# Rescheduling the GCN megakernel: fourteen narrow steps and one wide one, seven raw chunks, a new place for the late chunks' turn and project, a new order and d-row path in the last step

A Trainium2 kernel in raw Bass, reviewed for correctness before it was run.

## The reference

~~~python
import numpy as np
import jax
import jax.numpy as jnp
def _softmax(x, axis=-1):
    return jax.nn.softmax(x, axis=axis)
def _gelu(x):
    return jax.nn.gelu(x, approximate=True)
def _silu(x):
    return jax.nn.silu(x)
def _sigmoid(x):
    return jax.nn.sigmoid(x)
def _layernorm(x, axis=-1, eps=1e-05):
    m = jnp.mean(x, axis=axis, keepdims=True)
    v = jnp.var(x, axis=axis, keepdims=True)
    return (x - m) / jnp.sqrt(v + eps)
def _scatter_add(tgt, idx, src, axis=0):
    return tgt.at[idx].add(src)
def _segment_sum(src, seg, n):
    return jax.ops.segment_sum(src, seg, n)
kernel_name = 'mk_adj_preln_d1_adj_r2_1dba7e'
def setup_inputs(seed: int=0):
    np.random.seed(seed)
    _w = jnp.asarray
    def _rec_inputs():
        import jax
        import jax.numpy as jnp
        _gk = jax.random.key(seed)
        x = -0.0002928 + 1 * jax.random.normal(jax.random.fold_in(_gk, 1), (4096, 256), jnp.float32)
        _a = jax.random.bernoulli(jax.random.fold_in(_gk, 2), 0.000488281, (4096, 4096))
        _a = jnp.logical_or(_a, jnp.swapaxes(_a, -1, -2))
        _a = jnp.logical_or(_a, jnp.eye(4096, dtype=bool))
        _af = _a.astype(jnp.float32)
        _af = _af * jax.random.uniform(jax.random.fold_in(_gk, 3), (4096, 4096), jnp.float32, 0.05, 1)
        adj = _af
        return (x, adj)
    x, adj = _rec_inputs()
    def _L0_gnn_setup():
        import jax, jax.numpy as jnp
        import numpy as np
        N = 4096
        DIN = 256
        DOUT = 256
        key = jax.random.key(seed)
        k1, k2, k3 = jax.random.split(key, 3)
        x = jax.random.normal(k1, (N, DIN), dtype=jnp.float32)
        adj = jax.random.uniform(k2, (N, N), dtype=jnp.float32)
        W = jax.random.normal(k3, (DIN, DOUT), dtype=jnp.float32) * (1.0 / np.sqrt(DIN))
        b = jnp.zeros((DOUT,), dtype=jnp.float32)
        return {'x': x, 'adj': adj, 'W': W, 'b': b}
    _L0_gnn_all = _L0_gnn_setup()
    _L0_gnn_in = {k: v for k, v in _L0_gnn_all.items() if k in ('W', 'b')}
    del _L0_gnn_all
    return {'x': x, 'adj': adj, 'L0_gnn_W': _L0_gnn_in['W'], 'L0_gnn_b': _L0_gnn_in['b']}
def reference(x, adj, L0_gnn_W, L0_gnn_b):
    import jax
    import jax.numpy as jnp
    def _L0_gnn_ref(x, adj, W, b):
        import jax, jax.numpy as jnp
        import numpy as np
        N = 4096
        DIN = 256
        DOUT = 256
        rowsum = adj.sum(axis=1)
        d_inv_sqrt = jnp.where(rowsum > 0, rowsum ** (-0.5), 0.0)
        normalized_adj = d_inv_sqrt[:, None] * adj * d_inv_sqrt[None, :]
        support = normalized_adj @ x
        out = support @ W + b
        return jax.nn.relu(out)
    h = jnp.maximum(_layernorm(x, axis=-1), 0.0)
    x = x + _L0_gnn_ref(h, adj, L0_gnn_W, L0_gnn_b)
    return x
_drawn_inputs = setup_inputs
def setup_inputs(seed=0):
    import zlib
    import numpy as np
    out = dict(_drawn_inputs(seed))
    spreads = {'L0_gnn_b': (0.0, 0.1)}
    factors = {}
    for name, (base, spread) in spreads.items():
        noise = np.random.default_rng([zlib.crc32(name.encode()), seed]).standard_normal(out[name].shape)
        drawn = base * np.exp(spread * noise) if base else spread * noise
        out[name] = jnp.asarray(drawn.astype(out[name].dtype))
    for name, factor in factors.items():
        out[name] = (out[name] * factor).astype(out[name].dtype)
    return out
~~~

## The kernel before

This version passed the check below.

~~~python
from contextlib import ExitStack
import numpy as np
import concourse.bass as bass
from concourse import mybir
ALU = mybir.AluOpType
ACT = mybir.ActivationFunctionType
F32 = mybir.dt.float32
F32R = mybir.dt.float32r
P = 128
DMA = 16
EPS = 1e-5
TINY = float(np.finfo(np.float32).tiny)
PW = 512
BW = PW // P
SLOT = 4
WIDTHS = [2, 2, 2, 2, 2, 2, 4, 4, 4, 4, 4]
NP = 8
NB = 32
STEPS = len(WIDTHS)
LAST = STEPS - 1
FIRST = [sum(WIDTHS[:k]) for k in range(STEPS)]
NARROW = [w == 2 for w in WIDTHS]
RAW = 3
AHEAD = 5
HELD = 2
def chunk_of(k):
    c = k - 1
    return c if AHEAD <= c < NP else None
def panel_order(k):
    return list(range(HELD, NP)) + list(range(HELD)) if k == LAST else list(range(NP))
def slot_table():
    table = []
    for k, width in enumerate(WIDTHS):
        n = SLOT // width
        order = panel_order(k)
        for q in range(NP // n):
            table.append((k, q, order[q * n:(q + 1) * n]))
    return table
SLOTS = slot_table()
BASE = [next(g for g, slot in enumerate(SLOTS) if slot[0] == k) for k in range(STEPS)]
def nat_table():
    spread = {(2, 4): (2, 2, 0, 0), (2, 8): (2, 3, 3, 0), (4, 8): (1, 2, 1, 1, 1, 1, 1, 0)}
    table, m = [], 2 * WIDTHS[0]
    for k in range(LAST):
        for count in spread[WIDTHS[k], 2 * WIDTHS[k + 1]]:
            table.append(range(m, m + count))
            m += count
    return table + [range(0)] * (len(SLOTS) - len(table))
NATS = nat_table()
def scale_slots():
    table = {}
    for g, (k, q, _) in enumerate(SLOTS):
        for m in NATS[g]:
            if m % 2 and m // 2 >= RAW * BW:
                last = BASE[k + 1] - 1
                table.setdefault(min(g + 2, last), []).append(m // 2)
    return table
MADE = scale_slots()
def slot_done(g):
    k, q, panels = SLOTS[g]
    return NP * k + (q + 1) * len(panels) if g >= 0 else 0
def pieces(g):
    return sum(2 if NARROW[k] else 1 for k, _, _ in SLOTS[:g + 1]) if g >= 0 else 0
def at_least(eng, sem, value):
    if value > 0:
        eng.wait_ge(sem, value)
def build(nc, x, x_t, adj, adj_t, w, b, out):
    N, D = adj.shape[0], w.shape[0]
    FD = D // P
    HALF = N // 2
    LN = 3
    LA = 4
    RING = 3
    ROT = 2
    LX = 3
    adj_rows = adj.rearrange("(j p) (c k) -> j c p k", p=P, k=HALF)
    with ExitStack() as ctx:
        def sb(name, shape, dt=F32):
            return ctx.enter_context(nc.sbuf_tensor(name, shape, dt))
        def ps(name, shape):
            return ctx.enter_context(nc.psum_tensor(name, shape, F32))
        def sem(name):
            return ctx.enter_context(nc.semaphore(name))
        w_sb = sb("w_sb", [P, FD, D])
        b_sb = sb("b_sb", [P, FD])
        ident = sb("ident", [P, P])
        minus_half = sb("minus_half", [P, BW])
        stats = sb("stats", [P, NB, 6])
        mean2 = sb("mean2", [P, BW])
        mean_dif = sb("mean_dif", [P, BW])
        mean_dif2 = sb("mean_dif2", [P, BW])
        m2 = sb("m2", [P, BW])
        m2_eps = sb("m2_eps", [P, BW])
        var = sb("var", [P, BW])
        minus_mean = sb("minus_mean", [P, NB])
        rstd = sb("rstd", [P, NB])
        part = sb("part", [P, NB, 2])
        row_sum = sb("row_sum", [P, NB])
        row_safe = sb("row_safe", [P, NB])
        row_pos = sb("row_pos", [P, NB])
        row_pow = sb("row_pow", [P, NB])
        d = sb("d", [P, NB])
        s = sb("s", [P, NB])
        G = sb("G", [P, NB, 2, D], F32R)
        acc = sb("acc", [P, NP - HELD, FD, PW])
        nat = [sb(f"nat{e}", [P, HALF]) for e in range(LN)]
        at = [sb(f"at{e}", [P, SLOT, PW]) for e in range(LA)]
        hi = [sb(f"hi{e}", [P, SLOT, PW], F32R) for e in range(RING)]
        lo = [sb(f"lo{e}", [P, SLOT, PW], F32R) for e in range(RING)]
        turned = [sb(f"turned{e}", [P, BW * D]) for e in range(2)]
        def hT(c):
            return turned[c % 2][:, :].rearrange("p (f r) -> p f r", r=PW)
        def hW(c):
            return turned[c % 2][:, :].rearrange("p (t f) -> p t f", f=D)
        def h(c):
            if c == AHEAD - 1:
                flat = acc[:, NP - HELD - 1, :, :].rearrange("p f r -> p (f r)")
            elif c < AHEAD:
                e = c % 2
                flat = at[2 + c // 2][:, 2 * e:2 * e + 2, :].rearrange("p a k -> p (a k)")
            else:
                flat = turned[c % 2][:, :]
            return flat.rearrange("p (t f) -> p t f", f=D)
        def d_row(pos):
            r = pos // 2
            start = (r % 2) * 2 * PW + (pos % 2) * PW
            return nat[r // 2][:, start:start + PW]
        def d_rows(r):
            return nat[r // 2][:, (r % 2) * 2 * PW:(r % 2 + 1) * 2 * PW].rearrange("p (a k) -> p a k", k=PW)
        def d_wide(pos, t):
            start = (pos % 2) * PW + t * P
            return turned[0][:, start:start + P]
        def x_out(pos):
            e = pos % LX
            flat = nat[2][:, e * BW * D:(e + 1) * BW * D] if e < 2 else turned[1][:, :]
            return flat.rearrange("p (f r) -> p f r", r=PW)
        def total(pos):
            return acc[:, pos % (NP - HELD), :, :]
        held = [ps(f"held{e}", [P, FD, PW]) for e in range(HELD)]
        moved = [ps(f"moved{e}", [P, FD, PW]) for e in range(ROT)]
        x_landed = [sem(f"x_landed{e}") for e in range(AHEAD)]
        w_landed = sem("w_landed")
        b_landed = sem("b_landed")
        nat_landed = [sem(f"nat_landed{e}") for e in range(LN)]
        at_landed = [sem(f"at_landed{e}") for e in range(LA)]
        x_out_landed = [sem(f"x_out_landed{e}") for e in range(LX)]
        consts_made = sem("consts_made")
        stats_made = sem("stats_made")
        mean_ready = sem("mean_ready")
        rstd_ready = sem("rstd_ready")
        h_ready = sem("h_ready")
        h_turned = sem("h_turned")
        hT_ready = sem("hT_ready")
        hW_done = sem("hW_done")
        hW_ready = sem("hW_ready")
        raw_hi_made = sem("raw_hi_made")
        raw_ready = sem("raw_ready")
        nat_summed = sem("nat_summed")
        s_ready = sem("s_ready")
        G_hi_made = sem("G_hi_made")
        G_ready = sem("G_ready")
        hi_ready = sem("hi_ready")
        lo_ready = sem("lo_ready")
        panel_done = sem("panel_done")
        half_done = sem("half_done")
        taken = sem("taken")
        d_wide_ready = sem("d_wide_ready")
        d_turned = sem("d_turned")
        d_row_ready = sem("d_row_ready")
        scaled = sem("scaled")
        rectified = sem("rectified")
        out_ready = sem("out_ready")
        stored = [sem(f"stored{e}") for e in range(LX)]
        pool_step = sem("pool_step")
        uses = {}
        over = [None] * ROT
        def use(key, pair, signal, count):
            uses[key] = (pair, over[pair])
            over[pair] = (signal, count)
        for c in range(AHEAD):
            use(("turn", c), c % ROT, hT_ready, c + 1)
        gathered = 0
        for k in range(STEPS):
            for pos, i in enumerate(panel_order(k)):
                if i >= HELD:
                    use(("panel", k, i), gathered % ROT, taken, gathered + 1)
                    gathered += 1
                c = chunk_of(k)
                if c is not None and pos == 5:
                    use(("turn", c), gathered % ROT, hT_ready, c + 1)
                if c is not None and pos == 6:
                    use(("project", c), gathered % ROT, hW_ready, c - RAW + 1)
                if k == LAST and pos % 2 == 0:
                    use(("d_row", pos // 2), gathered % ROT, d_row_ready, pos // 2 + 1)
        def pair_of(key):
            return moved[uses[key][0]]
        def chunk_product(c):
            return held[c % 2] if c < AHEAD else pair_of(("project", c))
        def G_count(j):
            return j - RAW * BW + 1
        block = ctx.enter_context(nc.Block())
        @block.sync
        def _(sp):
            def load_x(c):
                if c >= AHEAD:
                    sp.wait_ge(G_ready, G_count(BW * (c - 1) - 1))
                sp.dma_start(h(c), x[c]).then_inc(x_landed[c % AHEAD], DMA)
            def load_nat(m):
                at_least(sp, nat_summed, m - LN + 1)
                sp.dma_start(nat[m % LN][:, :], adj_rows[m // 2, m % 2]).then_inc(nat_landed[m % LN], DMA)
            def load_slot(g):
                if g in (2, 3):
                    sp.wait_ge(h_turned, 2 * (g - 1))
                at_least(sp, lo_ready, pieces(g - LA))
                sp.dma_start(at[g % LA][:, :, :], adj_t[g]).then_inc(at_landed[g % LA], DMA)
            load_x(0)
            load_x(1)
            sp.dma_start(w_sb[:, :, :], w.rearrange("(f p) n -> p f n", p=P)).then_inc(w_landed, DMA)
            load_x(2)
            load_x(3)
            for m in range(2 * WIDTHS[0]):
                load_nat(m)
                if m == 1:
                    load_x(4)
            load_slot(0)
            load_slot(1)
            sp.dma_start(b_sb[:, :], b).then_inc(b_landed, DMA)
            order = panel_order(LAST)
            for g, (k, q, _) in enumerate(SLOTS):
                if k == LAST and q == 1:
                    sp.wait_ge(nat_summed, 2 * NB)
                    sp.wait_ge(G_ready, G_count(NB - 1))
                    for pos in range(LX):
                        sp.dma_start(x_out(pos), x_t[order[pos]]).then_inc(x_out_landed[pos], DMA)
                if q == 2 and chunk_of(k) is not None:
                    load_x(chunk_of(k))
                if not NARROW[k]:
                    if g + 2 < len(SLOTS):
                        load_slot(g + 2)
                for m in NATS[g]:
                    load_nat(m)
                if NARROW[k]:
                    load_slot(g + 2)
            for pos in range(NP - 1):
                sp.wait_ge(out_ready, pos + 1)
                sp.dma_start(out[order[pos]], x_out(pos)).then_inc(stored[pos % LX], DMA)
                if pos + LX < NP:
                    sp.wait_ge(stored[pos % LX], DMA * (pos // LX + 1))
                    sp.dma_start(x_out(pos), x_t[order[pos + LX]]).then_inc(x_out_landed[pos % LX], DMA)
            for f in range(FD):
                sp.wait_ge(out_ready, NP + f)
                sp.dma_start(out[order[NP - 1], :, f, :],
                             x_out(NP - 1)[:, f, :]).then_inc(stored[(NP - 1) % LX], DMA)
            for e in range(LX):
                pieces_stored = len(range(e, NP, LX)) + (FD - 1 if e == (NP - 1) % LX else 0)
                sp.wait_ge(stored[e], DMA * pieces_stored)
        @block.scalar
        def _(act):
            def sum_nat(m):
                act.wait_ge(nat_landed[m % LN], DMA * (m // LN + 1))
                nc.scalar.activation(nat[m % LN][:, :], nat[m % LN][:, :], ACT.Copy,
                                     accum_out=part[:, m // 2, m % 2:m % 2 + 1]).then_inc(nat_summed, 1)
            def round_slot(g):
                k = SLOTS[g][0]
                act.wait_ge(at_landed[g % LA], DMA * (g // LA + 1))
                at_least(act, panel_done, slot_done(g - RING))
                if not NARROW[k]:
                    nc.scalar.copy(hi[g % RING][:, :, :], at[g % LA][:, :, :]).then_inc(hi_ready, 1)
                    return
                for c in range(2):
                    j = FIRST[k] + c
                    act.wait_ge(s_ready, j + 1)
                    nc.scalar.activation(hi[g % RING][:, 2 * c:2 * c + 2, :], at[g % LA][:, 2 * c:2 * c + 2, :],
                                         ACT.Copy, scale=s[:, j:j + 1]).then_inc(hi_ready, 1)
            def take_turned(c):
                act.wait_ge(h_turned, c + 1)
                if 2 <= c < AHEAD:
                    act.wait_ge(hW_done, c - 1)
                nc.scalar.copy(hT(c), pair_of(("turn", c))[:, :, :]).then_inc(hT_ready, 1)
            def round_raw(c):
                act.wait_ge(hW_done, c + 1)
                nc.scalar.copy(G[:, BW * c:BW * (c + 1), 0, :],
                               held[c % 2][:, :, :].rearrange("p a (t f) -> p (a t) f", f=D)).then_inc(raw_hi_made, 1)
            def take_product(c):
                act.wait_ge(hW_done, c + 1)
                nc.scalar.copy(hW(c), chunk_product(c)[:, :, :].rearrange("p a (t f) -> p (a t) f", f=D)
                               ).then_inc(hW_ready, 1)
            def take_d_rows(r):
                act.wait_ge(d_turned, r + 1)
                act.wait_ge(nat_summed, 2 * NB)
                nc.scalar.copy(d_rows(r), pair_of(("d_row", r))[:, :, :]).then_inc(d_row_ready, 1)
            def rectify(pos, f):
                act.wait_ge(scaled, FD * pos + f + 1)
                nc.scalar.activation(total(pos)[:, f, :], total(pos)[:, f, :], ACT.Relu,
                                     bias=b_sb[:, f:f + 1]).then_inc(rectified, 1)
            take_turned(0)
            take_turned(1)
            sum_nat(0)
            round_raw(0)
            sum_nat(1)
            take_turned(2)
            sum_nat(2)
            round_raw(1)
            take_turned(3)
            sum_nat(3)
            round_raw(2)
            take_turned(4)
            round_slot(0)
            take_product(3)
            round_slot(1)
            take_product(4)
            for g, (k, q, _) in enumerate(SLOTS):
                c = chunk_of(k)
                if NARROW[k]:
                    for m in NATS[g]:
                        sum_nat(m)
                if g + 2 < len(SLOTS):
                    round_slot(g + 2)
                if c is not None and q == 5:
                    take_turned(c)
                if not NARROW[k]:
                    for m in NATS[g]:
                        sum_nat(m)
                if c is not None and q == 6:
                    take_product(c)
                if k == LAST:
                    if q == 0:
                        act.wait_ge(b_landed, DMA)
                    else:
                        for f in range(FD):
                            rectify(q - 1, f)
                    if q % 2 == 0:
                        take_d_rows(q // 2)
            for f in range(FD):
                rectify(NP - 1, f)
        @block.gpsimd
        def _(pool):
            step = [0]
            def then(ins):
                step[0] += 1
                ins.then_inc(pool_step, 1)
                pool.wait_ge(pool_step, step[0])
            then(nc.gpsimd.memset(minus_half[:, :], -0.5))
            then(nc.gpsimd.memset(ident[:, :], 0.0))
            nc.gpsimd.affine_select(out=ident[:, :], in_=ident[:, :], compare_op=ALU.not_equal, fill=1.0,
                                    base=0, pattern=[[-1, P]], channel_multiplier=1).then_inc(consts_made, 1)
            def mean_of(c):
                tiles = slice(c * BW, (c + 1) * BW)
                pool.wait_ge(stats_made, BW * (c + 1))
                then(nc.gpsimd.tensor_tensor(out=mean2[:, :], in0=stats[:, tiles, 1], in1=stats[:, tiles, 4],
                                             op=ALU.add))
                nc.gpsimd.tensor_scalar(minus_mean[:, tiles], mean2[:, :], -0.5, None,
                                        ALU.mult).then_inc(mean_ready, 1)
                pool.wait_ge(mean_ready, c + 1)
            def rstd_of(c):
                tiles = slice(c * BW, (c + 1) * BW)
                then(nc.gpsimd.tensor_tensor(out=mean_dif[:, :], in0=stats[:, tiles, 1], in1=stats[:, tiles, 4],
                                             op=ALU.subtract))
                then(nc.gpsimd.tensor_tensor(out=m2[:, :], in0=stats[:, tiles, 2], in1=stats[:, tiles, 5],
                                             op=ALU.add))
                then(nc.gpsimd.tensor_tensor(out=mean_dif2[:, :], in0=mean_dif[:, :], in1=mean_dif[:, :],
                                             op=ALU.mult))
                then(nc.gpsimd.tensor_scalar(m2_eps[:, :], m2[:, :], 1.0 / D, EPS, ALU.mult, ALU.add))
                then(nc.gpsimd.tensor_scalar(mean_dif2[:, :], mean_dif2[:, :], 0.25, None, ALU.mult))
                then(nc.gpsimd.tensor_tensor(out=var[:, :], in0=mean_dif2[:, :], in1=m2_eps[:, :], op=ALU.add))
                nc.gpsimd.tensor_tensor(out=rstd[:, tiles], in0=var[:, :], in1=minus_half[:, :],
                                        op=ALU.pow).then_inc(rstd_ready, 1)
            def scale_of(j):
                one = slice(j, j + 1)
                pool.wait_ge(nat_summed, 2 * (j + 1))
                then(nc.gpsimd.tensor_tensor(out=row_sum[:, one], in0=part[:, j, 0:1], in1=part[:, j, 1:2],
                                             op=ALU.add))
                nc.gpsimd.tensor_scalar(row_pos[:, one], row_sum[:, one], 0.0, None, ALU.is_gt)
                then(nc.gpsimd.tensor_scalar(row_safe[:, one], row_sum[:, one], TINY, None, ALU.max))
                then(nc.gpsimd.tensor_tensor(out=row_pow[:, one], in0=row_safe[:, one], in1=minus_half[:, 0:1],
                                             op=ALU.pow))
                then(nc.gpsimd.tensor_tensor(out=d[:, one], in0=row_pow[:, one], in1=row_pos[:, one], op=ALU.mult))
                pool.wait_ge(rstd_ready, j // BW + 1)
                nc.gpsimd.tensor_tensor(out=s[:, one], in0=d[:, one], in1=rstd[:, one],
                                        op=ALU.mult).then_inc(s_ready, 1)
            def widen(pos):
                i = panel_order(LAST)[pos]
                pool.wait_ge(G_ready, G_count(NB - BW - 1))
                at_least(pool, d_turned, pos // 2)
                for t in range(BW):
                    j = BW * i + t
                    wide = nc.gpsimd.tensor_scalar(d_wide(pos, t), ident[:, :], 0.0, d[:, j:j + 1], ALU.mult,
                                                   ALU.add)
                    if t < BW - 1:
                        then(wide)
                    else:
                        wide.then_inc(d_wide_ready, 1)
            mean_of(0)
            mean_of(1)
            rstd_of(0)
            mean_of(2)
            mean_of(3)
            mean_of(4)
            scale_of(0)
            rstd_of(1)
            scale_of(1)
            for k in range(LAST):
                first = FIRST[k + 1]
                for t in range(WIDTHS[k + 1]):
                    if t == 2 and chunk_of(k) is not None:
                        mean_of(chunk_of(k))
                        rstd_of(chunk_of(k))
                    scale_of(first + t)
                if 2 <= k + 2 < AHEAD:
                    rstd_of(k + 2)
            for pos in range(NP):
                widen(pos)
        @block.vector
        def _(dve):
            def take_stats(c):
                dve.wait_ge(x_landed[c % AHEAD], DMA * (c // AHEAD + 1))
                for t in range(BW):
                    nc.vector.bn_stats(stats[:, c * BW + t, :], h(c)[:, t, :]).then_inc(stats_made, 1)
            def centre(c):
                dve.wait_ge(mean_ready, c + 1)
                for t in range(BW):
                    j = BW * c + t
                    nc.vector.tensor_scalar(h(c)[:, t, :], h(c)[:, t, :], minus_mean[:, j:j + 1], 0.0,
                                            ALU.add, ALU.max).then_inc(h_ready, 1)
            def rest_of_raw(c):
                dve.wait_ge(raw_hi_made, c + 1)
                tiles = slice(BW * c, BW * (c + 1))
                nc.vector.tensor_tensor(out=G[:, tiles, 1, :],
                                        in0=held[c % 2][:, :, :].rearrange("p a (t f) -> p (a t) f", f=D),
                                        in1=G[:, tiles, 0, :].bitcast(F32), op=ALU.subtract).then_inc(raw_ready, 1)
            def make_G(j):
                c = j // BW
                own = hW(c)[:, j % BW, :]
                dve.wait_ge(hW_ready, c - RAW + 1)
                dve.wait_ge(s_ready, j + 1)
                nc.vector.tensor_scalar(G[:, j, 0, :], own, s[:, j:j + 1], None, ALU.mult).then_inc(G_hi_made, 1)
                dve.wait_ge(G_hi_made, G_count(j))
                nc.vector.scalar_tensor_tensor(out=G[:, j, 1, :], in0=own, scalar=s[:, j:j + 1],
                                               in1=G[:, j, 0, :].bitcast(F32), op0=ALU.mult,
                                               op1=ALU.subtract).then_inc(G_ready, 1)
            def subtract(g, c=0):
                k = SLOTS[g][0]
                dve.wait_ge(hi_ready, pieces(g - 1) + c + 1)
                at_least(dve, panel_done, slot_done(g - RING))
                if NARROW[k]:
                    j = FIRST[k] + c
                    tiles = slice(2 * c, 2 * c + 2)
                    nc.vector.scalar_tensor_tensor(out=lo[g % RING][:, tiles, :], in0=at[g % LA][:, tiles, :],
                                                   scalar=s[:, j:j + 1], in1=hi[g % RING][:, tiles, :].bitcast(F32),
                                                   op0=ALU.mult, op1=ALU.subtract).then_inc(lo_ready, 1)
                else:
                    nc.vector.tensor_tensor(out=lo[g % RING][:, :, :], in0=at[g % LA][:, :, :],
                                            in1=hi[g % RING][:, :, :].bitcast(F32),
                                            op=ALU.subtract).then_inc(lo_ready, 1)
            def gather(k, pos):
                i = panel_order(k)[pos]
                if i < HELD:
                    return
                dve.wait_ge(panel_done, NP * k + pos + 1)
                own = acc[:, i - HELD, :, :]
                pair = pair_of(("panel", k, i))
                if k == 0:
                    nc.vector.tensor_copy(own, pair[:, :, :]).then_inc(taken, 1)
                else:
                    dve.wait_ge(taken, (NP - HELD) * (k - 1) + i - HELD + 1)
                    nc.vector.tensor_tensor(out=own, in0=pair[:, :, :], in1=own, op=ALU.add).then_inc(taken, 1)
            def scale_rows(pos):
                i = panel_order(LAST)[pos]
                dve.wait_ge(d_row_ready, pos // 2 + 1)
                if i < HELD:
                    dve.wait_ge(out_ready, pos - (NP - HELD) + 1)
                    if pos < NP - 1:
                        dve.wait_ge(panel_done, NP * LAST + pos + 1)
                else:
                    dve.wait_ge(taken, (NP - HELD) * LAST + i - HELD + 1)
                for f in range(FD):
                    if pos == NP - 1:
                        dve.wait_ge(half_done, f + 1)
                    whole = held[i][:, f, :] if i < HELD else total(pos)[:, f, :]
                    nc.vector.tensor_tensor(out=total(pos)[:, f, :], in0=whole, in1=d_row(pos),
                                            op=ALU.mult).then_inc(scaled, 1)
            def add_x(pos):
                dve.wait_ge(rectified, FD * (pos + 1))
                dve.wait_ge(x_out_landed[pos % LX], DMA * (pos // LX + 1))
                nc.vector.tensor_tensor(out=x_out(pos), in0=total(pos), in1=x_out(pos),
                                        op=ALU.add).then_inc(out_ready, 1)
            def add_last_x(f):
                pos = NP - 1
                dve.wait_ge(rectified, FD * pos + f + 1)
                dve.wait_ge(x_out_landed[pos % LX], DMA * (pos // LX + 1))
                nc.vector.tensor_tensor(out=x_out(pos)[:, f, :], in0=total(pos)[:, f, :], in1=x_out(pos)[:, f, :],
                                        op=ALU.add).then_inc(out_ready, 1)
            take_stats(0)
            take_stats(1)
            centre(0)
            centre(1)
            take_stats(2)
            take_stats(3)
            centre(2)
            centre(3)
            take_stats(4)
            rest_of_raw(0)
            centre(4)
            rest_of_raw(1)
            rest_of_raw(2)
            for g in range(2):
                for c in range(2):
                    subtract(g, c)
            for g, (k, q, panels) in enumerate(SLOTS):
                c = chunk_of(k)
                if NARROW[k] and NARROW[SLOTS[g + 2][0]]:
                    for p in range(2):
                        gather(k, 2 * q + p)
                        subtract(g + 2, p)
                elif NARROW[k]:
                    for p in range(2):
                        gather(k, 2 * q + p)
                    subtract(g + 2)
                elif g + 2 < len(SLOTS):
                    subtract(g + 2)
                if c is not None and q == 3:
                    take_stats(c)
                if c is not None and q == 4:
                    centre(c)
                for j in MADE.get(g, ()):
                    make_G(j)
                if k == LAST and q >= 1:
                    add_x(q - 1)
                if not NARROW[k]:
                    gather(k, q)
                if k == LAST:
                    scale_rows(q)
            for f in range(FD):
                add_last_x(f)
        @block.tensor
        def _(pe):
            def pair_free(key):
                if uses[key][1] is not None:
                    signal, count = uses[key][1]
                    pe.wait_ge(signal, count)
            def turn(c):
                key = ("turn", c)
                pair_free(key)
                pe.wait_ge(h_ready, BW * (c + 1))
                for f in range(FD):
                    for t in range(BW):
                        mm = nc.tensor.transpose(pair_of(key)[:, f, t * P:(t + 1) * P],
                                                 h(c)[:, t, f * P:(f + 1) * P], ident[:, :])
                mm.then_inc(h_turned, 1)
            def project(c):
                half = BW // 2
                if c >= AHEAD:
                    pair_free(("project", c))
                elif c >= 2:
                    pe.wait_ge(raw_ready, c - 1)
                pe.wait_ge(hT_ready, c + 1)
                for a in range(2):
                    for t in range(half):
                        tile = half * a + t
                        for f in range(FD):
                            mm = nc.tensor.matmul(chunk_product(c)[:, a, t * D:(t + 1) * D],
                                                  hT(c)[:, f, tile * P:(tile + 1) * P], w_sb[:, f, :],
                                                  start=(f == 0), stop=(f == FD - 1))
                mm.then_inc(hW_done, 1)
            def multiply(k, pos, i, g, p):
                if i < HELD:
                    into = held[i]
                    if k == 0:
                        pe.wait_ge(hW_ready, 2 - i)
                else:
                    into = pair_of(("panel", k, i))
                    pair_free(("panel", k, i))
                n = len(SLOTS[g][2])
                outer = [(c, f) for f in range(FD) for c in range(WIDTHS[k])] if (k, pos) == (LAST, NP - 1) else \
                    [(c, f) for c in range(WIDTHS[k]) for f in range(FD)]
                for c, f in outer:
                    j = FIRST[k] + c
                    t = c * n + p
                    if f == 0 and (c == 0 or NARROW[k]):
                        pe.wait_ge(hi_ready, pieces(g - 1) + c + 1)
                        pe.wait_ge(lo_ready, pieces(g - 1) + c + 1)
                    if f == 0 and pos == 0:
                        if j < RAW * BW:
                            pe.wait_ge(raw_ready, j // BW + 1)
                        else:
                            pe.wait_ge(G_ready, G_count(j))
                    begins = c == 0 and (i >= HELD or k == 0)
                    ends = c == WIDTHS[k] - 1 and (i >= HELD or k == LAST)
                    big, small = (G[:, j, a, f * P:(f + 1) * P] for a in range(2))
                    nc.tensor.matmul(into[:, f, :], big, hi[g % RING][:, t, :], start=begins, stop=False)
                    nc.tensor.matmul(into[:, f, :], big, lo[g % RING][:, t, :], start=False, stop=False)
                    mm = nc.tensor.matmul(into[:, f, :], small, hi[g % RING][:, t, :], start=False, stop=ends)
                    if (k, pos) == (LAST, NP - 1) and c == WIDTHS[k] - 1:
                        mm.then_inc(half_done, 1)
                    if c == WIDTHS[k] // 2 - 1 and f == FD - 1:
                        amid(k, pos)
                if (k, pos) != (LAST, NP - 1):
                    mm.then_inc(panel_done, 1)
            def turn_d(r):
                key = ("d_row", r)
                pair_free(key)
                for a in range(2):
                    pe.wait_ge(d_wide_ready, 2 * r + a + 1)
                    for t in range(BW):
                        mm = nc.tensor.transpose(pair_of(key)[:, a, t * P:(t + 1) * P], d[:, 4*panel_order(LAST)[2*r+a]+t:4*panel_order(LAST)[2*r+a]+t+1].to_broadcast([P, P]),
                                                 ident[:, :])
                mm.then_inc(d_turned, 1)
            def amid(k, pos):
                if chunk_of(k) is not None and pos == 5:
                    turn(chunk_of(k))
                if chunk_of(k) is not None and pos == 6:
                    project(chunk_of(k))
                if k == LAST and pos % 2 == 0:
                    turn_d(pos // 2)
            pe.wait_ge(consts_made, 1)
            turn(0)
            turn(1)
            pe.wait_ge(w_landed, DMA)
            project(0)
            turn(2)
            project(1)
            turn(3)
            project(2)
            turn(4)
            project(3)
            project(4)
            for g, (k, q, panels) in enumerate(SLOTS):
                for p, i in enumerate(panels):
                    pos = q * len(panels) + p
                    multiply(k, pos, i, g, p)
def kernel(**inputs):
    import concourse.bacc as bacc
    from concourse.bass_utils import run_bass_kernel_spmd
    x, adj, w, b = (np.asarray(inputs[name]) for name in ("x", "adj", "L0_gnn_W", "L0_gnn_b"))
    n, dim = x.shape
    blocks = adj.reshape(NP, PW, NB, P)
    slots = [blocks[panels, :, FIRST[k]:FIRST[k] + WIDTHS[k], :].transpose(3, 2, 0, 1).reshape(P, SLOT, PW)
             for k, _, panels in SLOTS]
    arrays = {
        "in_x": np.ascontiguousarray(x.reshape(NP, BW, P, dim).transpose(0, 2, 1, 3)),
        "in_x_t": np.ascontiguousarray(x.reshape(NP, PW, dim // P, P).transpose(0, 3, 2, 1)),
        "in_adj": np.ascontiguousarray(adj),
        "in_adj_t": np.ascontiguousarray(np.stack(slots)),
        "in_w": np.ascontiguousarray(w),
        "in_b": np.ascontiguousarray(b.reshape(dim // P, P).T),
    }
    nc = bacc.Bacc("TRN2", target_bir_lowering=False, num_devices=1)
    args = [nc.dram_tensor(name, a.shape, mybir.dt.from_np(a.dtype), kind="ExternalInput").ap()
            for name, a in arrays.items()]
    out = nc.dram_tensor("out", arrays["in_x_t"].shape, F32, kind="ExternalOutput").ap()
    build(nc, *args, out)
    r = run_bass_kernel_spmd(nc, [arrays], core_ids=[0])
    return np.ascontiguousarray(np.asarray(r.results[0]["out"]).transpose(0, 3, 2, 1)).reshape(n, dim)
~~~

## The change

The adjacency is now walked in fourteen two-block steps and one four-block step, so the row scale `s` is folded into the adjacency slots for all but the last feature chunk. Chunks 3 to 6 therefore go into `G` unscaled, and only chunk 7 goes through `make_G`. Loading, measuring, centring, turning and projecting of chunks 5 to 7 are placed by small step tables, at panel 0 of chosen steps. The last step finishes held panel 0 first, and the transposes of `d` run on TensorE straight from `d`, without the widened copies GPSIMD used to make.

~~~diff
--- before.py
+++ after.py
@@ -12,23 +12,26 @@
 TINY = float(np.finfo(np.float32).tiny)
 PW = 512
 BW = PW // P
 SLOT = 4
-WIDTHS = [2, 2, 2, 2, 2, 2, 4, 4, 4, 4, 4]
+WIDTHS = [2] * 14 + [4]
 NP = 8
 NB = 32
 STEPS = len(WIDTHS)
 LAST = STEPS - 1
 FIRST = [sum(WIDTHS[:k]) for k in range(STEPS)]
 NARROW = [w == 2 for w in WIDTHS]
-RAW = 3
+RAW = 7
 AHEAD = 5
+TURNED_IN = {5: 5, 6: 7, 7: 10}
+LOADING = {k - 4 if c < 7 else k - 3: c for c, k in TURNED_IN.items()}
+MEASURING = {k - 2: c for c, k in TURNED_IN.items()}
+CENTRING = {k - 1: c for c, k in TURNED_IN.items()}
+TURNING = {k: c for c, k in TURNED_IN.items()}
+PROJECTING = {k + 1: c for c, k in TURNED_IN.items()}
 HELD = 2
-def chunk_of(k):
-    c = k - 1
-    return c if AHEAD <= c < NP else None
 def panel_order(k):
-    return list(range(HELD, NP)) + list(range(HELD)) if k == LAST else list(range(NP))
+    return [0] + list(range(HELD, NP)) + [1] if k == LAST else list(range(NP))
 def slot_table():
     table = []
     for k, width in enumerate(WIDTHS):
         n = SLOT // width
@@ -38,22 +41,23 @@
     return table
 SLOTS = slot_table()
 BASE = [next(g for g, slot in enumerate(SLOTS) if slot[0] == k) for k in range(STEPS)]
 def nat_table():
-    spread = {(2, 4): (2, 2, 0, 0), (2, 8): (2, 3, 3, 0), (4, 8): (1, 2, 1, 1, 1, 1, 1, 0)}
     table, m = [], 2 * WIDTHS[0]
-    for k in range(LAST):
-        for count in spread[WIDTHS[k], 2 * WIDTHS[k + 1]]:
-            table.append(range(m, m + count))
-            m += count
-    return table + [range(0)] * (len(SLOTS) - len(table))
+    for g in range(len(SLOTS)):
+        end = min(2 * WIDTHS[0] + min(2 * (g + 1), g + 3) + g // 13, 2 * NB)
+        table.append(range(m, end))
+        m = end
+    return table
 NATS = nat_table()
+def summed_in(j):
+    return next((g for g in range(len(SLOTS)) if 2 * j + 1 in NATS[g]), 0)
 def scale_slots():
     table = {}
     for g, (k, q, _) in enumerate(SLOTS):
         for m in NATS[g]:
             if m % 2 and m // 2 >= RAW * BW:
-                last = BASE[k + 1] - 1
+                last = BASE[LAST] - 1
                 table.setdefault(min(g + 2, last), []).append(m // 2)
     return table
 MADE = scale_slots()
 def slot_done(g):
@@ -126,17 +130,16 @@
             start = (r % 2) * 2 * PW + (pos % 2) * PW
             return nat[r // 2][:, start:start + PW]
         def d_rows(r):
             return nat[r // 2][:, (r % 2) * 2 * PW:(r % 2 + 1) * 2 * PW].rearrange("p (a k) -> p a k", k=PW)
-        def d_wide(pos, t):
-            start = (pos % 2) * PW + t * P
-            return turned[0][:, start:start + P]
         def x_out(pos):
             e = pos % LX
             flat = nat[2][:, e * BW * D:(e + 1) * BW * D] if e < 2 else turned[1][:, :]
             return flat.rearrange("p (f r) -> p f r", r=PW)
         def total(pos):
-            return acc[:, pos % (NP - HELD), :, :]
+            if pos == 0:
+                return turned[0][:, :].rearrange("p (f r) -> p f r", r=PW)
+            return acc[:, (pos - 1) % (NP - HELD), :, :]
         held = [ps(f"held{e}", [P, FD, PW]) for e in range(HELD)]
         moved = [ps(f"moved{e}", [P, FD, PW]) for e in range(ROT)]
         x_landed = [sem(f"x_landed{e}") for e in range(AHEAD)]
         w_landed = sem("w_landed")
@@ -163,9 +166,8 @@
         lo_ready = sem("lo_ready")
         panel_done = sem("panel_done")
         half_done = sem("half_done")
         taken = sem("taken")
-        d_wide_ready = sem("d_wide_ready")
         d_turned = sem("d_turned")
         d_row_ready = sem("d_row_ready")
         scaled = sem("scaled")
         rectified = sem("rectified")
@@ -184,15 +186,17 @@
             for pos, i in enumerate(panel_order(k)):
                 if i >= HELD:
                     use(("panel", k, i), gathered % ROT, taken, gathered + 1)
                     gathered += 1
-                c = chunk_of(k)
-                if c is not None and pos == 5:
-                    use(("turn", c), gathered % ROT, hT_ready, c + 1)
-                if c is not None and pos == 6:
-                    use(("project", c), gathered % ROT, hW_ready, c - RAW + 1)
-                if k == LAST and pos % 2 == 0:
-                    use(("d_row", pos // 2), gathered % ROT, d_row_ready, pos // 2 + 1)
+                if pos == 0 and k in TURNING:
+                    use(("turn", TURNING[k]), gathered % ROT, hT_ready, TURNING[k] + 1)
+                if pos == 0 and k in PROJECTING:
+                    c = PROJECTING[k]
+                    signal, count = (raw_ready, c + 1) if c < RAW else (hW_ready, c - RAW + 1)
+                    use(("project", c), gathered % ROT, signal, count)
+                if pos == 0 and k == LAST:
+                    for q in range(NP // 2):
+                        use(("d_row", q), (gathered + q) % ROT, d_row_ready, q + 1)
         def pair_of(key):
             return moved[uses[key][0]]
         def chunk_product(c):
             return held[c % 2] if c < AHEAD else pair_of(("project", c))
@@ -202,9 +206,9 @@
         @block.sync
         def _(sp):
             def load_x(c):
                 if c >= AHEAD:
-                    sp.wait_ge(G_ready, G_count(BW * (c - 1) - 1))
+                    sp.wait_ge(hW_done, c - 1)
                 sp.dma_start(h(c), x[c]).then_inc(x_landed[c % AHEAD], DMA)
             def load_nat(m):
                 at_least(sp, nat_summed, m - LN + 1)
                 sp.dma_start(nat[m % LN][:, :], adj_rows[m // 2, m % 2]).then_inc(nat_landed[m % LN], DMA)
@@ -231,16 +235,13 @@
                     sp.wait_ge(nat_summed, 2 * NB)
                     sp.wait_ge(G_ready, G_count(NB - 1))
                     for pos in range(LX):
                         sp.dma_start(x_out(pos), x_t[order[pos]]).then_inc(x_out_landed[pos], DMA)
-                if q == 2 and chunk_of(k) is not None:
-                    load_x(chunk_of(k))
-                if not NARROW[k]:
-                    if g + 2 < len(SLOTS):
-                        load_slot(g + 2)
+                if q == 0 and k in LOADING:
+                    load_x(LOADING[k])
                 for m in NATS[g]:
                     load_nat(m)
-                if NARROW[k]:
+                if g + 2 < len(SLOTS):
                     load_slot(g + 2)
             for pos in range(NP - 1):
                 sp.wait_ge(out_ready, pos + 1)
                 sp.dma_start(out[order[pos]], x_out(pos)).then_inc(stored[pos % LX], DMA)
@@ -279,9 +280,10 @@
                 nc.scalar.copy(hT(c), pair_of(("turn", c))[:, :, :]).then_inc(hT_ready, 1)
             def round_raw(c):
                 act.wait_ge(hW_done, c + 1)
                 nc.scalar.copy(G[:, BW * c:BW * (c + 1), 0, :],
-                               held[c % 2][:, :, :].rearrange("p a (t f) -> p (a t) f", f=D)).then_inc(raw_hi_made, 1)
+                               chunk_product(c)[:, :, :].rearrange("p a (t f) -> p (a t) f", f=D)
+                               ).then_inc(raw_hi_made, 1)
             def take_product(c):
                 act.wait_ge(hW_done, c + 1)
                 nc.scalar.copy(hW(c), chunk_product(c)[:, :, :].rearrange("p a (t f) -> p (a t) f", f=D)
                                ).then_inc(hW_ready, 1)
@@ -305,33 +307,31 @@
             sum_nat(3)
             round_raw(2)
             take_turned(4)
             round_slot(0)
-            take_product(3)
+            round_raw(3)
             round_slot(1)
-            take_product(4)
+            round_raw(4)
             for g, (k, q, _) in enumerate(SLOTS):
-                c = chunk_of(k)
-                if NARROW[k]:
-                    for m in NATS[g]:
-                        sum_nat(m)
+                for m in NATS[g]:
+                    sum_nat(m)
                 if g + 2 < len(SLOTS):
                     round_slot(g + 2)
-                if c is not None and q == 5:
-                    take_turned(c)
-                if not NARROW[k]:
-                    for m in NATS[g]:
-                        sum_nat(m)
-                if c is not None and q == 6:
-                    take_product(c)
+                if q == 0 and k in TURNING:
+                    take_turned(TURNING[k])
+                if q == 0 and k in PROJECTING:
+                    if PROJECTING[k] < RAW:
+                        round_raw(PROJECTING[k])
+                    else:
+                        take_product(PROJECTING[k])
                 if k == LAST:
                     if q == 0:
                         act.wait_ge(b_landed, DMA)
+                        for r in range(NP // 2):
+                            take_d_rows(r)
                     else:
                         for f in range(FD):
                             rectify(q - 1, f)
-                    if q % 2 == 0:
-                        take_d_rows(q // 2)
             for f in range(FD):
                 rectify(NP - 1, f)
         @block.gpsimd
         def _(pool):
@@ -377,20 +377,8 @@
                 then(nc.gpsimd.tensor_tensor(out=d[:, one], in0=row_pow[:, one], in1=row_pos[:, one], op=ALU.mult))
                 pool.wait_ge(rstd_ready, j // BW + 1)
                 nc.gpsimd.tensor_tensor(out=s[:, one], in0=d[:, one], in1=rstd[:, one],
                                         op=ALU.mult).then_inc(s_ready, 1)
-            def widen(pos):
-                i = panel_order(LAST)[pos]
-                pool.wait_ge(G_ready, G_count(NB - BW - 1))
-                at_least(pool, d_turned, pos // 2)
-                for t in range(BW):
-                    j = BW * i + t
-                    wide = nc.gpsimd.tensor_scalar(d_wide(pos, t), ident[:, :], 0.0, d[:, j:j + 1], ALU.mult,
-                                                   ALU.add)
-                    if t < BW - 1:
-                        then(wide)
-                    else:
-                        wide.then_inc(d_wide_ready, 1)
             mean_of(0)
             mean_of(1)
             rstd_of(0)
             mean_of(2)
@@ -398,19 +386,16 @@
             mean_of(4)
             scale_of(0)
             rstd_of(1)
             scale_of(1)
-            for k in range(LAST):
-                first = FIRST[k + 1]
-                for t in range(WIDTHS[k + 1]):
-                    if t == 2 and chunk_of(k) is not None:
-                        mean_of(chunk_of(k))
-                        rstd_of(chunk_of(k))
-                    scale_of(first + t)
-                if 2 <= k + 2 < AHEAD:
-                    rstd_of(k + 2)
-            for pos in range(NP):
-                widen(pos)
+            for j in range(WIDTHS[0], NB):
+                k = SLOTS[summed_in(j) - 1][0]
+                if k in MEASURING and SLOTS[summed_in(j - 1) - 1][0] < k:
+                    mean_of(MEASURING[k])
+                    rstd_of(MEASURING[k])
+                scale_of(j)
+                if j in (3, 5, 7):
+                    rstd_of((j + 1) // 2)
         @block.vector
         def _(dve):
             def take_stats(c):
                 dve.wait_ge(x_landed[c % AHEAD], DMA * (c // AHEAD + 1))
@@ -425,9 +410,9 @@
             def rest_of_raw(c):
                 dve.wait_ge(raw_hi_made, c + 1)
                 tiles = slice(BW * c, BW * (c + 1))
                 nc.vector.tensor_tensor(out=G[:, tiles, 1, :],
-                                        in0=held[c % 2][:, :, :].rearrange("p a (t f) -> p (a t) f", f=D),
+                                        in0=chunk_product(c)[:, :, :].rearrange("p a (t f) -> p (a t) f", f=D),
                                         in1=G[:, tiles, 0, :].bitcast(F32), op=ALU.subtract).then_inc(raw_ready, 1)
             def make_G(j):
                 c = j // BW
                 own = hW(c)[:, j % BW, :]
@@ -466,12 +451,12 @@
                     nc.vector.tensor_tensor(out=own, in0=pair[:, :, :], in1=own, op=ALU.add).then_inc(taken, 1)
             def scale_rows(pos):
                 i = panel_order(LAST)[pos]
                 dve.wait_ge(d_row_ready, pos // 2 + 1)
-                if i < HELD:
+                if pos == NP - 1:
                     dve.wait_ge(out_ready, pos - (NP - HELD) + 1)
-                    if pos < NP - 1:
-                        dve.wait_ge(panel_done, NP * LAST + pos + 1)
+                elif i < HELD:
+                    dve.wait_ge(panel_done, NP * LAST + pos + 1)
                 else:
                     dve.wait_ge(taken, (NP - HELD) * LAST + i - HELD + 1)
                 for f in range(FD):
                     if pos == NP - 1:
@@ -505,10 +490,10 @@
             rest_of_raw(2)
             for g in range(2):
                 for c in range(2):
                     subtract(g, c)
+                rest_of_raw(3 + g)
             for g, (k, q, panels) in enumerate(SLOTS):
-                c = chunk_of(k)
                 if NARROW[k] and NARROW[SLOTS[g + 2][0]]:
                     for p in range(2):
                         gather(k, 2 * q + p)
                         subtract(g + 2, p)
@@ -517,19 +502,20 @@
                         gather(k, 2 * q + p)
                     subtract(g + 2)
                 elif g + 2 < len(SLOTS):
                     subtract(g + 2)
-                if c is not None and q == 3:
-                    take_stats(c)
-                if c is not None and q == 4:
-                    centre(c)
+                if q == 0 and k in PROJECTING and PROJECTING[k] < RAW:
+                    rest_of_raw(PROJECTING[k])
+                if q == 0 and k in MEASURING:
+                    take_stats(MEASURING[k])
+                if q == 0 and k in CENTRING:
+                    centre(CENTRING[k])
                 for j in MADE.get(g, ()):
                     make_G(j)
-                if k == LAST and q >= 1:
-                    add_x(q - 1)
-                if not NARROW[k]:
+                if k == LAST:
+                    if q >= 1:
+                        add_x(q - 1)
                     gather(k, q)
-                if k == LAST:
                     scale_rows(q)
             for f in range(FD):
                 add_last_x(f)
         @block.tensor
@@ -540,11 +526,11 @@
                     pe.wait_ge(signal, count)
             def turn(c):
                 key = ("turn", c)
                 pair_free(key)
-                pe.wait_ge(h_ready, BW * (c + 1))
-                for f in range(FD):
-                    for t in range(BW):
+                for t in range(BW):
+                    pe.wait_ge(h_ready, BW * c + t + 1)
+                    for f in range(FD):
                         mm = nc.tensor.transpose(pair_of(key)[:, f, t * P:(t + 1) * P],
                                                  h(c)[:, t, f * P:(f + 1) * P], ident[:, :])
                 mm.then_inc(h_turned, 1)
             def project(c):
@@ -565,9 +551,9 @@
             def multiply(k, pos, i, g, p):
                 if i < HELD:
                     into = held[i]
                     if k == 0:
-                        pe.wait_ge(hW_ready, 2 - i)
+                        pe.wait_ge(raw_ready, AHEAD - i)
                 else:
                     into = pair_of(("panel", k, i))
                     pair_free(("panel", k, i))
                 n = len(SLOTS[g][2])
@@ -591,28 +577,31 @@
                     nc.tensor.matmul(into[:, f, :], big, lo[g % RING][:, t, :], start=False, stop=False)
                     mm = nc.tensor.matmul(into[:, f, :], small, hi[g % RING][:, t, :], start=False, stop=ends)
                     if (k, pos) == (LAST, NP - 1) and c == WIDTHS[k] - 1:
                         mm.then_inc(half_done, 1)
-                    if c == WIDTHS[k] // 2 - 1 and f == FD - 1:
-                        amid(k, pos)
+                    if pos == 0 and c < WIDTHS[k] - 1 and f == FD - 1:
+                        amid(k, c)
                 if (k, pos) != (LAST, NP - 1):
                     mm.then_inc(panel_done, 1)
             def turn_d(r):
                 key = ("d_row", r)
                 pair_free(key)
                 for a in range(2):
-                    pe.wait_ge(d_wide_ready, 2 * r + a + 1)
+                    i = panel_order(LAST)[2 * r + a]
                     for t in range(BW):
-                        mm = nc.tensor.transpose(pair_of(key)[:, a, t * P:(t + 1) * P], d[:, 4*panel_order(LAST)[2*r+a]+t:4*panel_order(LAST)[2*r+a]+t+1].to_broadcast([P, P]),
-                                                 ident[:, :])
+                        j = BW * i + t
+                        pe.wait_ge(s_ready, j + 1)
+                        mm = nc.tensor.transpose(pair_of(key)[:, a, t * P:(t + 1) * P],
+                                                 d[:, j:j + 1].to_broadcast([P, P]), ident[:, :])
                 mm.then_inc(d_turned, 1)
-            def amid(k, pos):
-                if chunk_of(k) is not None and pos == 5:
-                    turn(chunk_of(k))
-                if chunk_of(k) is not None and pos == 6:
-                    project(chunk_of(k))
-                if k == LAST and pos % 2 == 0:
-                    turn_d(pos // 2)
+            def amid(k, c):
+                if k in TURNING:
+                    turn(TURNING[k])
+                if k in PROJECTING:
+                    project(PROJECTING[k])
+                if k == LAST and c >= 1:
+                    turn_d(2 * c - 2)
+                    turn_d(2 * c - 1)
             pe.wait_ge(consts_made, 1)
             turn(0)
             turn(1)
             pe.wait_ge(w_landed, DMA)
~~~

## The check

The check is the build for the chip, then a run in the instruction-level simulator with its race detector on. The run must end, and the outputs must be finite and agree with the reference within bounds. The ways it can end:

A. it passes
B. a data race: two accesses to the same memory (SBUF, PSUM or DRAM) that nothing orders, a PSUM bank conflict among them
C. a semaphore race: a wait that different increments can meet, or an increment or clear that is not ordered with a wait and can change what the wait sees
D. deadlock or hang: instructions wait on each other for ever, whether the build finds the cycle, the simulator stops, or the run times out
E. NaN or inf turns up in an output or on the way
F. wrong values: finite, but they differ from the reference by more than the check allows
G. a read of memory that was never written or still holds another tile's data, or an access out of bounds
H. the build refuses the kernel: no space, an operand or instruction that the hardware rules do not allow, or a check of the builder such as low-precision accumulation
I. the chip stops the program with an error

## The review, before the run

Numbers used: 64 slots, g = 4k+q for k < 14 and 56+q for k = 14. LOADING {1:5, 3:6, 7:7}, MEASURING {3:5, 5:6, 8:7}, CENTRING {4:5, 6:6, 9:7}, TURNING {5:5, 7:6, 10:7}, PROJECTING {6:5, 8:6, 11:7}.

**Row sums and scales.** `nat_table` ends at m = 64 in slot 53, with no gap or repeat. ACT rounds the first slot of step k' at g = 4k'-2 and needs m up to 4k'+3. For k' = 1, 2, 4 and 13 that half is summed at g = 1, 5, 13 and 46, against use at g = 2, 6, 14 and 50. Safe.

**GPSIMD order.** `mean_of(5)`, `(6)` and `(7)` fall before `scale_of(9)`, `(14)` and `(20)`, once each. DVE takes those stats at g = 12, 20 and 32, needing scales only up to j = 7, 11 and 17. No cycle. `rstd_ready` still rises in chunk order. Rewriting `var` without a wait on `rstd_ready` for the preceding `rstd_of`, with only the `pool_step` waits between, also occurred in the passing version (1→2, 2→3).

**turned[0], turned[1].** `sp.wait_ge(hW_done, c - 1)` gives 4, 5 and 6, that is project(3), (4) and (5). Each is the last reader of the half that `h(5)`, `h(6)` or `h(7)` lands in. `hT(c)` overwrites `h(c)` only after `h_turned` reaches c+1. `hW(7)` is written after `hW_done` 8 and read until `G_ready` 4, which sync awaits before `x_out(2)` lands there. `total(0)` takes turned[0]. Its last reader, project(6), precedes DVE through `hW_done`, `raw_hi_made` and `rest_of_raw(6)`.

**held banks.** Chunk 3 uses held[1], chunk 4 held[0]. `pe.wait_ge(raw_ready, AHEAD - i)` waits for 5 on held[0] and 4 on held[1]. DVE produces 4 after `subtract(0)` and 5 after `subtract(1)`, which need nothing from `multiply`.

**moved rotation (least trusted).** `gathered` is 6k when step k starts, so the turn and project of chunks 5 to 7 take pair 0. They wait for `taken` 6k-1, the previous step's panel 6. Panel 2 then waits for `hT_ready`, `raw_ready` 6 or 7, or `hW_ready` 1. ACT and DVE supply these at q = 0, after work on slot g+2 that needs only the previous step's panels.

In step 14, d_row 0 to 3 use pairs 0, 1, 0, 1 after `taken` 83, `taken` 84, `d_row_ready` 1 and `d_row_ready` 2. Panels 2 and 3 then wait for `d_row_ready` 3 and 4. PE issues them in this order at c = 1 and c = 2. ACT's four `take_d_rows` follow `round_slot(58)`, which needs `panel_done` 112, already reached.

**PSUM groups.** Inserted transposes and projections start groups only in `moved` banks. The open groups in `held` are in other banks, and a starting matmul clears written bits only in its own bank (Trainium skill, "PSUM — Partial Sum Buffer").

**d reads.** `pe.wait_ge(s_ready, j + 1)` covers `d[:, j]`, written and awaited on GPSIMD before `s`. The broadcast operand is unchanged.

**Last step.** `total(1..6)` maps to `acc[:, pos-1]`, the accumulators of panels 2 to 7. `total(7)` reuses `acc[:, 0]` after `out_ready` 2. held[0] is read after `panel_done` 113, held[1] per bank after `half_done`. `nat_summed` 64 guards d_rows in nat[0] and nat[1] and x_out in nat[2].

**G.** `raw_ready` 1 to 7 covers j < 28. `make_G(28..31)` runs at g = 50, 52, 54 and 55, with counts 1 to 4.

**turn.** `pe.wait_ge(h_ready, BW * c + t + 1)` matches one increment per centred tile. `h_turned` sits on the last transpose.

**Names, space, numerics.** No use of `chunk_of`, `widen` or `d_wide_ready` remains. Allocations are unchanged. The hi/lo split is the same, and the scale is applied exactly once: on the adjacency for j < 28, in `G` from 28.

A 89%, B 3%, C 1%, D 3%, E 0.5%, F 1.5%, G 1%, H 0.5%, I 0.5%.

Forecast: A

## The result

The version passed the check.

## An earlier try

An earlier version of this change deadlocked:

~~~text
DeadlockException: Deadlock detected!
simulate(): machine quiescent with 14 timeline(s) still parked — deadlock:
  core 0 I-1253: parked on SemWait { wait: SyncWait { sync_type: semaphore, id: 128, ant_name: Some("nat_summed"), wait_mode: sem_ge_imm, wait_value: Some(38), wait_reg: None }, receive_overhead_ns: 35 }
  core 0 I-1255: parked on DeviceAcquire { device: Engine { engine: Pool, component: WAIT_STAGE }, role: OTHER, parts: DeviceParts { mask: 65535, mode: 0 } }
  core 0 I-1256: parked on DeviceAcquire { device: Engine { engine: Pool, component: WAIT_STAGE }, role: OTHER, parts: DeviceParts { mask: 65535, mode: 0 } }
  core 0 I-1258: parked on DeviceAcquire { device: Engine { engine: Pool, component: WAIT_STAGE }, role: OTHER, parts: DeviceParts { mask: 65535, mode: 0 } }
  core 0 I-1260: parked on DeviceAcquire { device: Engine { engine: Pool, component: WAIT_STAGE }, role: OTHER, parts: DeviceParts { mask: 65535, mode: 0 } }
  core 0 I-1262: parked on DeviceAcquire { device: Engine { engine: Pool, component: WAIT_STAGE }, role: OTHER, parts: DeviceParts { mask: 65535, mode: 0 } }
[cut]
~~~

From that version to this one:

~~~diff
--- before.py
+++ after.py
@@ -44,11 +44,13 @@
 def nat_table():
     table, m = [], 2 * WIDTHS[0]
     for g in range(len(SLOTS)):
-        end = min(2 * WIDTHS[0] + max(g + 3, 2 * (g + 1) if g < 2 else 0) + g // 13, 2 * NB)
-        table.append(range(m, max(m, end)))
-        m = max(m, end)
+        end = min(2 * WIDTHS[0] + min(2 * (g + 1), g + 3) + g // 13, 2 * NB)
+        table.append(range(m, end))
+        m = end
     return table
 NATS = nat_table()
+def summed_in(j):
+    return next((g for g in range(len(SLOTS)) if 2 * j + 1 in NATS[g]), 0)
 def scale_slots():
     table = {}
     for g, (k, q, _) in enumerate(SLOTS):
@@ -376,7 +378,6 @@
                 pool.wait_ge(rstd_ready, j // BW + 1)
                 nc.gpsimd.tensor_tensor(out=s[:, one], in0=d[:, one], in1=rstd[:, one],
                                         op=ALU.mult).then_inc(s_ready, 1)
-            measured = set()
             mean_of(0)
             mean_of(1)
             rstd_of(0)
@@ -387,10 +388,8 @@
             rstd_of(1)
             scale_of(1)
             for j in range(WIDTHS[0], NB):
-                g = next(g for g in range(len(SLOTS)) if 2 * j + 1 in NATS[g])
-                k, q, _ = SLOTS[g]
-                if q == 1 and k in MEASURING and g not in measured:
-                    measured.add(g)
+                k = SLOTS[summed_in(j) - 1][0]
+                if k in MEASURING and SLOTS[summed_in(j - 1) - 1][0] < k:
                     mean_of(MEASURING[k])
                     rstd_of(MEASURING[k])
                 scale_of(j)
~~~

## Why

The shown evidence on this change is one passing run and one deadlock of an earlier try. That try differs only in `nat_table` and in how GPSIMD places `mean_of` and `rstd_of`.

**Measuring on GPSIMD, which the earlier try decides.** That try emitted `mean_of` for chunks 5 to 7 only under `if q == 1 and k in MEASURING and g not in measured`, where slot g sums the odd half 2j+1. From slot 2 on, both tables end at 4 + (g+3) + g//13.

- Slot 13 (k = 3) sums halves 19 and 20, so chunk 5 was measured before `scale_of(9)`.
- Slot 33 (k = 8) sums half 41, so chunk 7 was placed before `scale_of(20)`.
- Slot 21 (k = 5) sums half 28 alone. No odd half falls there, so `mean_of(6)` was never emitted.

In DVE code order, slot 24 runs `subtract` for slot 26, then `rest_of_raw(5)`, then `centre(6)`. That waits with `dve.wait_ge(mean_ready, c + 1)` for 7, and only 6 increments come before it. The seventh would have come from `mean_of(7)`, which stands behind `scale_of(19)` in GPSIMD order.

- PE finishes slot 25, so `panel_done` is 52. It then stops at panel 4 of step 6, whose pair needs a `taken` that DVE has not given.
- ACT sums half 35 in slot 27, so `nat_summed` is 36. It stops in `round_slot(29)`, which needs `panel_done` 54.
- GPSIMD, at `scale_of(18)`, waits for `nat_summed` 38.

The last item is the printed wait: `nat_summed` with `wait_value: Some(38)`. The DVE, PE and ACT positions are worked out from the code, since the list is cut.

The new test compares steps: `if k in MEASURING and SLOTS[summed_in(j - 1) - 1][0] < k:`. It fires at the first j whose slot, less one, lies in the step, whichever slot that is. It gives j = 9, 14 and 20, once each. Chunk 6 waits for stats that DVE takes at slot 20, after `subtract` for slot 22, which needs s only to j = 11. GPSIMD has already given s to j = 13, so no loop closes through the scales.

**Rotation of `moved`.** The turns and projections of chunks 5 to 7 sit at panel 0, where `gathered` is 6k, so they take pair 0 after `taken` 6k-1. The last step uses `(gathered + q) % ROT`, so four d rows take pairs 0, 1, 0, 1, and panels 2 and 3 wait for `d_row_ready` 3 and 4. PE issues them in that order in `amid`. Entering the uses in another order than PE's could put a wait on the wrong signal (not run).

**Held banks.** `pe.wait_ge(raw_ready, AHEAD - i)` gives 5 for held[0] and 4 for held[1], the last raw chunk in each. The old wait on `hW_ready` would need 2 for held[0], while only chunk 7, projected in step 11, now raises it, so step 0 could not start (not run).

**Shared buffers.** `sp.wait_ge(hW_done, c - 1)` frees the half of `turned` for chunks 5, 6 and 7. One less would name the `project` that reads the other half (not run). `total(7)` and `total(1)` are both `acc[:, 0]`, and `out_ready` 2 means that `add_x(1)` has finished.

**d rows.** `pe.wait_ge(s_ready, j + 1)` covers `d`, because GPSIMD waits for the write of `d` before it computes `s`.

**Not settled.** No run has only one half of the repair. The `nat_table` edit moves just half 6 from slot 0 to slot 1, and the trace above does not need it. The pass does not show how much slack any wait has.

## On a chip

No run on a chip is shown. The Trainium skill's "PSUM — Partial Sum Buffer" page, measured on trn2, supports starting groups in `moved` while the groups in `held` stay open, since a starting matmul clears bits only in its own bank. Nothing shown tests the transposes that read `d` through `to_broadcast` on silicon, or the speed of the new order.

## The review in hindsight

The forecast was right. The deciding step was the line that `mean_of(5)`, `(6)` and `(7)` "fall before `scale_of(9)`, `(14)` and `(20)`, once each". The earlier try fails exactly that count: chunk 6 is missing there. Counting the placements with numbers, rather than trusting the tables, is what separates the two versions.

The same paragraph also compared the scales DVE needs before each `take_stats` (to j = 7, 11 and 17) with those GPSIMD gives before it waits. That checks another way to hang, a measurement placed too early. The rotation counts (`taken` 6k-1, then 83 and 84, then `d_row_ready` 1 to 4) agree with the code.

One real weakness is small. The paragraph quotes no line for the placement test and shows no steps from slot to half to j. A reader cannot tell from it how near the condition lies to dropping a chunk, though this was the most delicate place. The review gave "least trusted" to the `moved` rotation instead.

## What to carry to other kernels

When one engine's instructions are placed by a test on a schedule table, list each placement with its number and check that every chunk appears exactly once. A test that needs a certain item to fall in a certain slot can silently emit nothing. In a deadlock report, the printed waiter may be a victim: follow the waits back to the one whose increment was never emitted or stands behind the waiter. After a table is reshaped, redo this count on every engine that indexes by it.
